# A change to a kernel

A Trainium2 kernel in raw Bass. Each change is traced through the code before it is run; then its result is given, and at the end why.

## The inputs

From the reference program:

~~~python
kernel_name = 'mk_seq_postln_d1_jaxref_r8_c23313'
_drawn_inputs = setup_inputs
def setup_inputs(seed: int=0):
    np.random.seed(seed)
    _w = jnp.asarray
    def _L0_attn_setup():
        import math
        import jax, jax.numpy as jnp
        import numpy as np
        B, C, D = (4, 256, 128)
        DQ = DV = 64
        H = 16
        key = jax.random.key(seed)
        kx, kq, kk, kv, kw = jax.random.split(key, 5)
        x = jax.random.normal(kx, (B, C, D), dtype=jnp.float32)
        Q = jax.random.normal(kq, (DQ, D, H), dtype=jnp.float32) / math.sqrt(D)
        K = jax.random.normal(kk, (DQ, D, H), dtype=jnp.float32) / math.sqrt(D)
        V = jax.random.normal(kv, (DV, D, H), dtype=jnp.float32) / math.sqrt(D)
        W = jax.random.normal(kw, (D, DV, H), dtype=jnp.float32) / math.sqrt(DV)
        return {'x': x, 'Q': Q, 'K': K, 'V': V, 'W': W}
    _L0_attn_in = _L0_attn_setup()
    def _L0_ffn_setup():
        import jax, jax.numpy as jnp
        import numpy as np
        B, T, C, H, E, K = (4, 128, 128, 512, 8, 2)
        key = jax.random.key(seed)
        ks = jax.random.split(key, 5)
        scale = 0.02
        return {'x': jax.random.normal(ks[0], (B, T, C), dtype=jnp.float32), 'Wg': jax.random.normal(ks[1], (C, E), dtype=jnp.float32) * scale, 'W1': jax.random.normal(ks[2], (E, C, H), dtype=jnp.float32) * scale, 'W3': jax.random.normal(ks[3], (E, C, H), dtype=jnp.float32) * scale, 'W2': jax.random.normal(ks[4], (E, H, C), dtype=jnp.float32) * scale}
    _L0_ffn_in = _L0_ffn_setup()
    _d = {'L0_attn_x': _L0_attn_in['x'], 'L0_attn_Q': _L0_attn_in['Q'], 'L0_attn_K': _L0_attn_in['K'], 'L0_attn_V': _L0_attn_in['V'], 'L0_attn_W': _L0_attn_in['W'], 'L0_ffn_Wg': _L0_ffn_in['Wg'], 'L0_ffn_W1': _L0_ffn_in['W1'], 'L0_ffn_W3': _L0_ffn_in['W3'], 'L0_ffn_W2': _L0_ffn_in['W2']}
    _x0 = _d['L0_attn_x']
    _d['L0_attn_x'] = jax.random.normal(jax.random.fold_in(jax.random.key(seed), 1), (32, 256, 128), dtype=_x0.dtype)
    del _x0
    return _d
def setup_inputs(seed=0):
    import zlib
    import numpy as np
    out = dict(_drawn_inputs(seed))
    spreads = {}
    factors = {'L0_attn_Q': 8.0,
     'L0_attn_K': 8.0,
     'L0_ffn_Wg': 7.786,
     'L0_ffn_W1': 6.866,
     'L0_ffn_W3': 6.826,
     'L0_ffn_W2': 6.834}
    for name, (base, spread) in spreads.items():
        noise = np.random.default_rng([zlib.crc32(name.encode()), seed]).standard_normal(out[name].shape)
        drawn = base * np.exp(spread * noise) if base else spread * noise
        out[name] = jnp.asarray(drawn.astype(out[name].dtype))
    for name, factor in factors.items():
        out[name] = (out[name] * factor).astype(out[name].dtype)
    return out
~~~

## The kernel

This version passes the check below. Parts that the changes do not touch are left out, as marked.

~~~python
from contextlib import ExitStack
import concourse.bass as bass
from concourse import mybir
F32 = mybir.dt.float32
F32R = mybir.dt.float32r
BF16 = mybir.dt.bfloat16
I32 = mybir.dt.int32
U32 = mybir.dt.uint32
ALU = mybir.AluOpType
ACT = mybir.ActivationFunctionType
AX = mybir.AxisListType
P = 128
BIG = 1.0e30
EPS = 1e-05
def wait_alone(eng, met, *waits):
    waits = [(s, c if isinstance(c, int) else eng.to_reg(c)) for s, c in waits]
    eng.wait_ge(met, 1)
    for s, c in waits:
        if not isinstance(c, int) or c > 0:
            eng.wait_ge(s, c)
def attention_phase(nc, ctx, keep, xT, x, wq, wk, wv, wz, wg, w1, w3, w2, x1_dram, slot_list):
    NB, C, D = x.shape
    N = NB * C
    E = wg.shape[1]
    F = w1.shape[2]
    GROUPS = 2 * (C // P) * 2
    H, HD = 16, 64
    NP = H // 2
    CHOOSE, ASSIGN, SCATTER = NP - 2, NP, NP
    U_LAG = 2
    UC = 8
    TC = C // P
    TRIPS = NB // 2
    SCALE = 1.0 / P
    RAW = 8
    REGION = N
    def sb(name, shape, dt=F32):
        return ctx.enter_context(nc.sbuf_tensor(name, shape, dt))
    def sem(name):
        return ctx.enter_context(nc.semaphore(name))
# ... lines 41 to 77 left out
    slot_f = sb("slot_f", [P, GROUPS])
    slot_u = sb("slot_u", [P, GROUPS], U32)
    entry = sb("entry", [P, GROUPS, 3], U32)
    entry_step = sb("entry_step", [P, GROUPS, 2], I32)
    blank = keep["w2"][:].rearrange("p e f -> p (e f)")[:, 0:slot_list.shape[0] // P * 3].bitcast(U32).rearrange("p (r w) -> p r w", w=3)
    region_i = sb("region_i", [P, E], I32)
    table = keep["table"]
    TILES = table.shape[2]
    region_f = sb("region_f", [P, E])
    used = sb("used", [P, E])
    used_i = sb("used_i", [P, E], I32)
    tiles_i = sb("tiles_i", [P, E], I32)
    tiles = sb("tiles", [P, E])
    upto = [sb(f"upto{i}", [P, E]) for i in range(2)]
    jump = sb("jump", [P, E])
    tile_i = sb("tile_i", [P, TILES], I32)
    tile_n = sb("tile_n", [P, TILES])
    past, past_j = (w_raw[:].rearrange("p a b -> p (a b)")[:, n * TILES * E:(n + 1) * TILES * E]
                    .rearrange("p (t e) -> p t e", e=E) for n in range(2))
    expert_f = sb("expert_f", [P, TILES])
    row_f = sb("row_f", [P, TILES])
    row_g = sb("row_g", [P, TILES])
    tri = sb("tri", [P, P], BF16)
    ones_b = sb("ones_b", [P, P], BF16)
    x1_cen = [sb(f"x1_cen{i}", [P, TC, D]) for i in range(2)]
    neghalf = sb("neghalf", [P, TC])
    eps = sb("eps", [P, TC])
    ident = keep["ident"]
    mask = sb("mask", [P, 2 * P])
    S = [ctx.enter_context(nc.psum_tensor(f"psS{i}", [P, 1024], F32)) for i in range(2)]
    T = ctx.enter_context(nc.psum_tensor("psT", [P, 512], F32))
    Z = [ctx.enter_context(nc.psum_tensor(f"psZ{i}", [P, 512], F32)) for i in range(2)]
    M = ctx.enter_context(nc.psum_tensor("psM", [P, 512], F32))
    WQK = [S[n // 2][:, n % 2 * 512:n % 2 * 512 + 512] for n in range(4)]
    WVZ = [T[:], Z[0][:], Z[1][:], M[:]]
    SCORES = [[(h * C, C), (2 * C + h * P, P)] for h in range(2)]
    BLOCKS = [[(2 * C + h * P, h * C, 0, 0), (h * C, h * C + P, 0, 1), (h * C + P, 2 * C + h * P, 1, 1)] for h in range(2)]
# ... lines 115 to 118 left out
    w_ready = sem("w_ready")
    consts = sem("consts")
    xt_landed = [sem(f"xt_landed{i}") for i in range(2)]
    xr_landed = [sem(f"xr_landed{i}") for i in range(2)]
# ... lines 123 to 148 left out
    lg_ready = sem("lg_ready")
    wg_landed = sem("wg_landed")
    route_step = sem("route_step")
    onehot_ready = sem("onehot_ready")
    gap_ready = sem("gap_ready")
    egap_ready = sem("egap_ready")
    prefix_done = sem("prefix_done")
    place_ready = sem("place_ready")
    entry_ready = sem("entry_ready")
    entry_next = sem("entry_next")
    table_step = sem("table_step")
    blank_ready = sem("blank_ready")
    lists_written = sem("lists_written")
    route_init = sem("route_init")
    f_landed = [sem(f"f_landed{i}") for i in range(RAW)]
    w2_landed = sem("w2_landed")
    f_hi_done = sem("f_hi_done")
    f_ready = sem("f_ready")
    x1_stored = [sem(f"x1_stored{i}") for i in range(2)]
    block = ctx.enter_context(nc.Block())
    def wait(eng, s, count):
        if not isinstance(count, int) or count > 0:
            eng.wait_ge(s, count)
    w_hi, w_lo, count = keep["w_hi"], keep["w_lo"], keep["count"]
    pieces = [(m, e) for m in range(2) for e in range(E)]
    def raw_piece(n):
        n %= RAW
        return w_raw[:, n // 2, (n % 2) * F:(n % 2 + 1) * F]
    class At:
        def __init__(self, i, k, first, last):
            self.i, self.k, self.first, self.last = i, k, first, last
            self.kb, self.hp = k // NP, k % NP
        def pair(self, off):
            return self.i * (2 * NP) + (self.k + off)
        def has(self, off):
            return (not self.first or self.k + off >= 0) and (not self.last or self.k + off < 2 * NP)
        def batch(self, off):
            return self.i * 2 + (self.kb + off)
        def has_batch(self, off):
            return (not self.first or self.kb + off >= 0) and (not self.last or self.kb + off < 2)
        def u_piece(self):
            off = 1 if self.hp >= U_LAG else 0
            if self.has_batch(off) and not (self.first and self.kb + off == 0):
                return off, (self.hp - U_LAG) % UC
            return None
        def has_route(self, hp):
            return self.k % (2 * NP) == hp and not (self.first and self.k < 2 * NP)
        def trip(self):
            return self.i + (self.k // (2 * NP) - 1)
        def hp_of(self, off):
            return (self.k + off) % NP
        def par(self, off):
            return (self.k + off) % 2
        def bpar(self, off):
            return (self.kb + off) % 2
    def trips(eng, step, tail):
        for k in range(2 * NP):
            step(At(0, k, True, False))
        with eng.Fori(1, TRIPS - 1) as i:
            for k in range(2 * NP):
                step(At(i, k, False, False))
        for k in range(2 * NP + tail):
            step(At(TRIPS - 1, k, False, True))
    DRAIN = 2 * NP
    @block.sync
    def _(sp):
        def load_xT(b, j):
            sp.dma_start(xT_raw[j][:], xT[bass.ds(b, 1)].rearrange("b p c -> p (b c)")).then_inc(xt_landed[j], 16)
        load_xT(0, 0)
        for dst, w in ((wk_raw, wk), (wq_raw, wq)):
            sp.dma_start(dst, w).then_inc(wqk_landed, 16)
        for dst, w in ((wv_raw, wv), (wz_raw, wz)):
            sp.dma_start(dst, w).then_inc(wvz_landed, 16)
        def load_x(b, j):
            sp.dma_start(x_res[j][:], x[bass.ds(b, 1)].rearrange("b (t p) d -> p (b t) d", p=P)).then_inc(xr_landed[j], 16)
        def step(at):
            if at.hp != 0:
                return
            if at.has_batch(2):
                wait(sp, xt_split, at.batch(1))
                load_xT(at.batch(2), at.bpar(2))
            if at.has_batch(-1):
                wait(sp, x1_ready, at.batch(0))
                sp.dma_start(x1_dram[bass.ds(at.batch(-1), 1)].rearrange("b (t p) d -> p (b t) d", p=P),
                             x1_cur[at.bpar(-1)][:]).then_inc(x1_stored[at.bpar(-1)], 16)
            if at.has_batch(1):
                wait(sp, r_ready, at.batch(0))
                load_x(at.batch(1), at.bpar(1))
        load_x(0, 0)
        load_xT(1, 1)
        sp.dma_start(wg_sb[:], wg).then_inc(wg_landed, 16)
        trips(sp, step, 1 + NP)
        for j in range(2):
            sp.wait_ge(x1_stored[j], 16 * TRIPS)
    @block.gpsimd
    def _(pool):
        nc.gpsimd.memset(ident[:], 0.0).then_inc(consts, 1)
        nc.gpsimd.memset(mask[:], 0.0).then_inc(consts, 1)
        nc.gpsimd.memset(tri[:], 1.0).then_inc(consts, 1)
        nc.gpsimd.memset(ones_b[:], 1.0).then_inc(consts, 1)
        nc.gpsimd.memset(neghalf[:], -0.5).then_inc(consts, 1)
        nc.gpsimd.memset(eps[:], EPS).then_inc(consts, 1)
        pool.wait_ge(consts, 6)
        nc.gpsimd.affine_select(out=ident[:], in_=ident[:], compare_op=ALU.not_equal, fill=1.0, base=0,
                                pattern=[[-1, P]], channel_multiplier=1).then_inc(consts, 1)
        nc.gpsimd.affine_select(out=mask[:, P:], in_=mask[:, P:], compare_op=ALU.is_ge, fill=BIG, base=0,
                                pattern=[[-1, P]], channel_multiplier=1).then_inc(consts, 1)
        nc.gpsimd.affine_select(out=tri[:], in_=tri[:], compare_op=ALU.is_gt, fill=0.0, base=0,
                                pattern=[[1, P]], channel_multiplier=-1).then_inc(consts, 1)
        rows = slot_list.shape[0] // P
        nc.gpsimd.memset(blank, 0).then_inc(blank_ready, 1)
        pool.wait_ge(blank_ready, 1)
        nc.gpsimd.iota(blank[:, :, 1], pattern=[[1, rows]], base=2 * N, channel_multiplier=rows).then_inc(blank_ready, 1)
        pool.wait_ge(blank_ready, 2)
        pool.dma_start(slot_list.rearrange("(p r) w -> p r w", r=rows), blank).then_inc(lists_written, 16)
        for w, choice in ((0, 0), (1, N)):
            nc.gpsimd.iota(entry[:, :, w].bitcast(I32), pattern=[[P, GROUPS // 2], [choice, 2]], base=-P * GROUPS // 2,
                           channel_multiplier=1).then_inc(route_init, 1)
        nc.gpsimd.iota(entry_step[:], pattern=[[0, GROUPS * 2]], base=P * GROUPS // 2, channel_multiplier=0).then_inc(route_init, 1)
        nc.gpsimd.iota(desc_i[:], pattern=[[0, GROUPS // 2], [-1, E]], base=E, channel_multiplier=0).then_inc(route_init, 1)
        nc.gpsimd.iota(region_i[:], pattern=[[REGION, E]], base=0, channel_multiplier=0).then_inc(route_init, 1)
        nc.gpsimd.iota(tile_i[:], pattern=[[1, TILES]], base=0, channel_multiplier=0).then_inc(route_init, 1)
        def load_piece(n):
            m, e = pieces[n]
            pool.dma_start(raw_piece(n), (w1, w3)[m][e]).then_inc(f_landed[n % RAW], 16)
        def split_piece(n):
            m, e = pieces[n]
            pool.wait_ge(f_hi_done, n + 1)
            nc.gpsimd.tensor_tensor(w_lo[m][:, e], raw_piece(n), w_hi[m][:, e].bitcast(F32), ALU.subtract).then_inc(f_ready, 1)
            if n + RAW < len(pieces):
                pool.wait_ge(f_ready, n + 1)
                load_piece(n + RAW)
        def written(t, g):
            return t * (GROUPS * 16) + (g + 1) * 16
        def advance(t):
            pool.wait_ge(lists_written, written(t, 0))
            places = entry[:, :, 0:2].bitcast(I32)
            nc.gpsimd.tensor_tensor(places, places, entry_step[:], ALU.add).then_inc(entry_next, 1)
        def scatter(t, g):
            wait_alone(pool, consts, (entry_ready, t + 1), (lists_written, written(t, g)))
            nc.gpsimd.indirect_dma_start(out=slot_list, out_offset=bass.IndirectOffsetOnAxis(ap=slot_u[:, g:g + 1], axis=0),
                                         in_=entry[:, g], in_offset=None).then_inc(lists_written, 16)
        def scale(at):
            n = at.pair(0)
            j = at.par(0)
            pool.wait_ge(rinv_done, n + 1)
            for c, (o, w) in enumerate(SCORES[0]):
                p = p_sb[j][:, o:o + 2 * w].rearrange("p (h k) -> p h k", h=2)
                last = nc.gpsimd.tensor_tensor(p, p, rinv[j][:, :, c:c + 1].to_broadcast([P, 2, w]), ALU.mult)
            last.then_inc(p_scaled, 1)
        def split(b, j, n_trip):
            pool.wait_ge(xt_landed[j], n_trip)
            wait(pool, scores_done, (b - 1) * NP)
            wait(pool, u_done, (b - 1) * UC)
            pool.wait_ge(xt_hi_done, b + 1)
            nc.gpsimd.tensor_tensor(xT_lo[j][:], xT_raw[j][:], xT_hi[j][:].bitcast(F32), ALU.subtract).then_inc(xt_split, 1)
        def step(at):
            if at.first and 2 * at.k < len(pieces):
                for n in (2 * at.k, 2 * at.k + 1):
                    split_piece(n)
            if at.has(0):
                scale(at)
            if at.has_route(CHOOSE):
                advance(at.trip())
            if at.k % (2 * NP) >= SCATTER and at.has_route(at.k % (2 * NP)):
                scatter(at.trip(), at.k % (2 * NP) - SCATTER)
            if at.hp == NP - 1 and at.has_batch(2):
                split(at.batch(2), at.bpar(2), (at.i + (at.kb + 2) // 2) * 16 + 16)
            if at.hp == 2 and at.has_batch(-1):
                j = at.bpar(-1)
                b = at.batch(-1)
                wait(pool, stats_done, b + 1)
                if not (at.first and at.kb < 3):
                    wait(pool, x1_stored[j], at.i * 16 + ((at.kb - 1) // 2) * 16)
                nc.gpsimd.tensor_tensor(veps[j][:], mv[j][:, :, 1], eps[:], ALU.add).then_inc(veps_done, 1)
                pool.wait_ge(veps_done, b + 1)
                nc.gpsimd.tensor_tensor(rstd[j][:], veps[j][:], neghalf[:], ALU.pow).then_inc(rstd_done, 1)
                pool.wait_ge(rstd_done, b + 1)
                nc.gpsimd.tensor_tensor(x1_cen[j][:], r_sb[j][:], mv[j][:, :, 0:1].to_broadcast([P, TC, D]),
                                        ALU.subtract).then_inc(cen_done, 1)
                pool.wait_ge(cen_done, b + 1)
                nc.gpsimd.tensor_tensor(x1_cur[j][:], x1_cen[j][:], rstd[j][:].unsqueeze(2).to_broadcast([P, TC, D]),
                                        ALU.mult).then_inc(x1_ready, 1)
        for n in range(RAW):
            load_piece(n)
        split(0, 0, 16)
        split(1, 1, 16)
        pool.wait_ge(lists_written, 16)
        for e in range(E):
            pool.dma_start(keep["w2"][:, e].rearrange("p (a c) -> p a c", c=D),
                           w2[e].rearrange("(a p) c -> p a c", p=P)).then_inc(w2_landed, 16)
        pool.wait_ge(w2_landed, 16 * E)
        trips(pool, step, DRAIN)
        pool.wait_ge(lists_written, written(TRIPS, 0))
    @block.scalar
    def _(act):
        def w_high(ready, products, hi, scale):
            act.wait_ge(ready, 1)
            for q, product in enumerate(products):
                nc.scalar.activation(hi[:, q * 512:q * 512 + 512], product, ACT.Copy, scale=scale).then_inc(w_hi_done, 1)
        def t_high(at, off):
            n = at.pair(off)
            act.wait_ge(t_done, n + 1)
            wait(act, scores_done, n - 1)
            nc.scalar.activation(t_hi[at.par(off)][:], T[:], ACT.Copy).then_inc(t_hi_done, 1)
        def xt_high(b, j, n_trip):
            act.wait_ge(xt_landed[j], n_trip)
            wait(act, scores_done, (b - 1) * NP)
            wait(act, u_done, (b - 1) * UC)
            nc.scalar.activation(xT_hi[j][:], xT_raw[j][:], ACT.Copy).then_inc(xt_hi_done, 1)
        def u_copy(b, j, c):
            act.wait_ge(u_done, b * UC + (c + 1))
            if c == 0:
                wait(act, z_step, (b - 1) * NP)
            t, quarter = c % 2, c // 2
            nc.scalar.activation(u_sb[j][:, t, quarter * 512:quarter * 512 + 512], M[:], ACT.Copy).then_inc(u_evac, 1)
        def step(at):
            if at.has(1):
                t_high(at, 1)
            if at.has(0):
                n = at.pair(0)
                j = at.par(0)
                wait(act, pT_done, n - 1)
                wait(act, rinv_done, n - 1)
                for c in range(2):
                    act.wait_ge(max_done, n * 4 + (c * 2 + 2))
                    for h in range(2):
                        o, w = SCORES[h][c]
                        nc.scalar.activation(p_sb[j][:, o:o + w], S[j][:, o:o + w], ACT.Exp, bias=nmax[j][:, h, c:c + 1],
                                             scale=-1.0, accum_out=rsum[j][:, h, c:c + 1]).then_inc(p_ready, 1)
            if at.first and 2 * at.k < len(pieces):
                for n in (2 * at.k, 2 * at.k + 1):
                    m, e = pieces[n]
                    act.wait_ge(f_landed[n % RAW], n // RAW * 16 + 16)
                    nc.scalar.activation(w_hi[m][:, e], raw_piece(n), ACT.Copy).then_inc(f_hi_done, 1)
            if at.hp == 4 and at.has_batch(-1):
                act.wait_ge(x1T_done, at.batch(0))
                wait(act, logits_done, at.batch(-1))
                nc.scalar.activation(x1T_sb[:], Z[at.bpar(-1)][:, 0:C], ACT.Copy).then_inc(x1T_evac, 1)
            if at.has_route(CHOOSE):
                act.wait_ge(gap_ready, at.trip() + 1)
                wait(act, entry_ready, at.trip())
                nc.scalar.activation(egap[:], gap[:], ACT.Exp).then_inc(egap_ready, 1)
            if at.hp == NP - 1 and at.has_batch(2):
                xt_high(at.batch(2), at.bpar(2), (at.i + (at.kb + 2) // 2) * 16 + 16)
            if at.u_piece():
                off, c = at.u_piece()
                u_copy(at.batch(off), at.bpar(off), c)
# ... lines 397 to 405 left out
    def _(dve):
        def w_low(products, hi, lo, scale, before):
            for q, product in enumerate(products):
                cols = slice(q * 512, q * 512 + 512)
                dve.wait_ge(w_hi_done, before + q + 1)
                nc.vector.scalar_tensor_tensor(out=lo[:, cols], in0=product, scalar=scale, in1=hi[:, cols].bitcast(F32),
                                               op0=ALU.mult, op1=ALU.subtract).then_inc(w_ready, 1)
        def t_low(at, off):
            j = at.par(off)
            dve.wait_ge(t_hi_done, at.pair(off + 1))
            nc.vector.tensor_tensor(t_lo[j][:], T[:], t_hi[j][:].bitcast(F32), ALU.subtract).then_inc(t_split, 1)
        w_low(WQK, wqk_hi, wqk_lo, -SCALE, 0)
        w_low(WVZ, wvz_hi, wvz_lo, 1.0 / H, 4)
        def step(at):
            if at.has(0):
                n = at.pair(0)
                j = at.par(0)
                wait_alone(dve, consts, (scores_done, n + 1), (p_ready, (n - 1) * 4))
                for c in range(2):
                    for h in range(2):
                        o, w = SCORES[h][c]
                        s_ap = S[j][:, o:o + w]
                        nc.vector.tensor_tensor_reduce(out=s_ap, in0=s_ap, in1=mask[:, 2 * P - w:], scale=1.0, scalar=3.0e38,
                                                       op0=ALU.add, op1=ALU.min, accum_out=nmax[j][:, h, c:c + 1]).then_inc(max_done, 1)
            if at.has(1):
                t_low(at, 1)
            if at.has(-1):
                n = at.pair(-1)
                j = at.par(-1)
                dve.wait_ge(pT_done, n + 1)
                wait(dve, z_step, n - 1)
                nc.vector.tensor_copy(pT_sb[j][:], S[j][:, 0:3 * C]).then_inc(pT_evac, 1)
            if at.has(0):
                n = at.pair(0)
                j = at.par(0)
                dve.wait_ge(p_ready, n * 4 + 4)
                wait(dve, p_scaled, n - 1)
                nc.vector.reciprocal(rinv[j][:], rsum[j][:]).then_inc(rinv_done, 1)
            if at.hp == 2 and at.has_batch(-1):
                b, j = at.batch(-1), at.bpar(-1)
                dve.wait_ge(z_step, at.batch(0) * NP)
                dve.wait_ge(xr_landed[j], (at.i + (at.kb - 1) // 2) * 16 + 16)
                wait(dve, x1_ready, b - 1)
                nc.vector.tensor_tensor(r_sb[j][:], Z[j][:, 0:TC * D].rearrange("p (t d) -> p t d", t=TC), x_res[j][:],
                                        ALU.add).then_inc(r_ready, 1)
                dve.wait_ge(r_ready, b + 1)
                for t in range(TC):
                    last = nc.vector.bn_stats(stats[j][:, t], r_sb[j][:, t])
                last.then_inc(bn_done, 1)
                wait_alone(dve, consts, (bn_done, b + 1))
                for t in range(TC):
                    last = nc.vector.bn_aggr(mv[j][:, t], stats[j][:, t])
                last.then_inc(stats_done, 1)
            if at.hp == 5 and at.has_batch(-1):
                jt = at.bpar(-1) * TC
                dve.wait_ge(logits_done, at.batch(0))
                nc.vector.tensor_copy(lg[:, jt:jt + TC], Z[at.bpar(-1)][:, 0:TC * E].rearrange("p (t e) -> p t e", e=E)).then_inc(lg_ready, 1)
            if at.has_route(CHOOSE):
                choose(at.trip())
            if at.has_route(ASSIGN):
                assign(at.trip(), Z[at.bpar(0)])
        T4 = GROUPS // 2
        STEPS = 16
        def choose(t):
            n = [0]
            def link(ins):
                n[0] += 1
                ins.then_inc(route_step, 1)
                dve.wait_ge(route_step, t * STEPS + n[0])
# ... lines 475 to 490 left out
        def assign(t, prefix):
            n = [11]
            def link(ins):
                n[0] += 1
                ins.then_inc(route_step, 1)
                dve.wait_ge(route_step, t * STEPS + n[0])
# ... lines 497 to 500 left out
            link(nc.vector.tensor_tensor(place[:], place[:], onehot[:].rearrange("p t c e -> p (t c) e"), ALU.mult))
            nc.vector.tensor_tensor(count[:], count[:], counts[:, GROUPS], ALU.add).then_inc(place_ready, 1)
            link(nc.vector.tensor_reduce(slot_f[:], place[:], AX.X, ALU.add))
            nc.vector.tensor_copy(slot_u[:], slot_f[:])
            dve.wait_ge(egap_ready, t + 1)
            link(nc.vector.tensor_scalar(egap1[:], egap[:], 1.0, None, ALU.add))
            w = entry[:].rearrange("p (t c) w -> p t c w", c=2)[:, :, :, 2].bitcast(F32)
            link(nc.vector.reciprocal(w[:, :, 0], egap1[:]))
            nc.vector.tensor_tensor(w[:, :, 1], w[:, :, 0], egap[:], ALU.mult).then_inc(entry_ready, 1)
            assert n[0] == STEPS
        def make_table():
            n = [0]
            def link(ins):
                n[0] += 1
                ins.then_inc(table_step, 1)
                dve.wait_ge(table_step, n[0])
            dve.wait_ge(place_ready, TRIPS)
            dve.wait_ge(f_ready, len(pieces))
            link(nc.vector.tensor_copy(region_f[:], region_i[:]))
            link(nc.vector.tensor_tensor(used[:], count[:], region_f[:], ALU.subtract))
            link(nc.vector.tensor_scalar(used_i[:], used[:], float(P - 1), None, ALU.add))
            link(nc.vector.tensor_scalar(tiles_i[:], used_i[:], P.bit_length() - 1, None, ALU.logical_shift_right))
            link(nc.vector.tensor_copy(tiles[:], tiles_i[:]))
            link(nc.vector.tensor_copy(upto[0][:], tiles[:]))
            for k, d in enumerate((1, 2, 4)):
                a, b = upto[k % 2], upto[(k + 1) % 2]
                nc.vector.tensor_copy(b[:, 0:d], a[:, 0:d])
                link(nc.vector.tensor_tensor(b[:, d:E], a[:, d:E], a[:, 0:E - d], ALU.add))
            total = upto[1]
            link(nc.vector.tensor_scalar(jump[:], tiles[:], -float(P), float(REGION), ALU.mult, ALU.add))
            link(nc.vector.tensor_copy(tile_n[:], tile_i[:]))
            link(nc.vector.tensor_tensor(past[:], tile_n[:].unsqueeze(2).to_broadcast([P, TILES, E]),
                                         total[:].unsqueeze(1).to_broadcast([P, TILES, E]), ALU.is_ge))
            nc.vector.tensor_reduce(expert_f[:], past[:], AX.X, ALU.add)
            link(nc.vector.tensor_tensor(past_j[:], past[:], jump[:].unsqueeze(1).to_broadcast([P, TILES, E]), ALU.mult))
            link(nc.vector.tensor_reduce(row_f[:], past_j[:], AX.X, ALU.add))
            link(nc.vector.scalar_tensor_tensor(out=row_g[:], in0=tile_n[:], scalar=float(P), in1=row_f[:], op0=ALU.mult, op1=ALU.add))
            nc.vector.tensor_scalar(table[:, 0], row_g[:], float(E * REGION), None, ALU.min)
            nc.vector.tensor_scalar(table[:, 1], expert_f[:], float(E - 1), None, ALU.min)
        dve.wait_ge(route_init, 6)
        nc.vector.tensor_copy(desc[:], desc_i[:]).then_inc(route_init, 1)
        nc.vector.tensor_copy(count[:], region_i[:]).then_inc(route_init, 1)
        dve.wait_ge(route_init, 8)
        t_low(At(0, 0, True, False), 0)
        trips(dve, step, DRAIN)
        make_table()
    @block.tensor
    def _(pe):
        def project(at, off):
            n = at.pair(off)
            cols = slice(at.hp_of(off) * P, at.hp_of(off) * P + P)
            b_off = (at.k + off) // NP - at.kb
            if at.hp_of(off) == 0:
# ... lines 554 to 556 left out
            for h in range(2):
                out = T[:, h * C:h * C + C]
                cols = slice((2 * at.hp_of(off) + h) * D, (2 * at.hp_of(off) + h + 1) * D)
                nc.tensor.matmul(out, wqk_hi[:, cols], xT_hi[j][:], start=True, stop=False)
                nc.tensor.matmul(out, wqk_hi[:, cols], xT_lo[j][:], start=False, stop=False)
# ... lines 562 to 603 left out
        def u_chunk(b, j, c):
# ... lines 605 to 610 left out
            nc.tensor.matmul(M[:], xT_lo[j][:, rows], wvz_hi[:, cols], start=False, stop=False)
            nc.tensor.matmul(M[:], xT_hi[j][:, rows], wvz_lo[:, cols], start=False, stop=True).then_inc(u_done, 1)
        def step(at):
            if at.has(0):
                scores(at)
            if at.has(1):
                project(at, 1)
            b, hp = at.batch(0), at.hp
            aux = Z[at.bpar(-1)]
            if hp == 4 and at.has_batch(-1):
                pe.wait_ge(x1_ready, b)
                j = at.bpar(-1)
                for t in range(TC):
                    last = nc.tensor.transpose(aux[:, t * P:t * P + P], x1_cur[j][:, t], ident[:])
                last.then_inc(x1T_done, 1)
            if hp == 5 and at.has_batch(-1):
                pe.wait_ge(x1T_evac, b)
                for t in range(TC):
                    last = nc.tensor.matmul(aux[:, t * E:t * E + E], x1T_sb[:, t * P:t * P + P], wg_sb[:], start=True, stop=True)
                last.then_inc(logits_done, 1)
            if at.has_route(ASSIGN):
                pe.wait_ge(onehot_ready, at.trip() + 1)
                aux = Z[at.bpar(0)]
                oh = onehot_b[:].rearrange("p t c e -> p (t c) e")
                nc.tensor.matmul(aux[:, 0:GROUPS * E], tri[:], oh.rearrange("p g e -> p (g e)"), start=True, stop=False,
                                 skip_group_check=True)
                for g in range(GROUPS):
                    last = nc.tensor.matmul(aux[:, (g + 1) * E:(GROUPS + 1) * E].rearrange("p (g e) -> p g e", e=E), ones_b[:],
                                            oh[:, g:g + 1].to_broadcast([P, GROUPS - g, E]), start=False,
                                            stop=(g == GROUPS - 1), skip_group_check=True)
                last.then_inc(prefix_done, 1)
            if at.has(-1):
                transpose_p(at, -1)
            if at.has(-2):
                values(at, -2)
            if at.u_piece():
                off, c = at.u_piece()
                u_chunk(at.batch(off), at.bpar(off), c)
        pe.wait_ge(consts, 9)
        for landed, done, products, left, right in ((wqk_landed, wqk_done, WQK, wk_raw, wq_raw),
                                                    (wvz_landed, wvz_done, WVZ, wv_raw, wz_raw)):
# ... lines 652 to 661 left out
def experts_phase(nc, ctx, keep, x1, slot_list, y, x1_all):
# ... lines 663 to 665 left out
    table, ident = keep["table"], keep["ident"]
    E, F = w1_hi.shape[1:]
    N = x1.shape[0] * x1.shape[1]
    D = x1.shape[2]
    A = F // P
    REGION = N
    RING = 8
    LAG = 5
    TILES = table.shape[2]
    TRIP = 2 * RING
    TRIPS = (TILES + RING) // TRIP
    assert TRIPS * TRIP == TILES + RING
    def sb(name, shape, dt=F32):
        return ctx.enter_context(nc.sbuf_tensor(name, shape, dt))
    def ps(name):
        return ctx.enter_context(nc.psum_tensor(name, [P, 512], F32))
    def sem(name):
        return ctx.enter_context(nc.semaphore(name))
    entry = [sb(f"slots{i}", [P, 3], U32) for i in range(RING)]
    xg = [sb(f"xg{i}", [P, D]) for i in range(RING)]
    xg_hi = [sb(f"xg_hi{i}", [P, P], F32R) for i in range(RING)]
    xg_lo = [sb(f"xg_lo{i}", [P, P], F32R) for i in range(RING)]
    gate = [sb(f"gate{i}", [P, F]) for i in range(2)]
    hid = [sb(f"hid{i}", [P, F]) for i in range(2)]
    hidT_sb = [sb(f"hidT_sb{i}", [P, F]) for i in range(2)]
    y_sb = [sb(f"y_sb{i}", [P, D]) for i in range(RING)]
    H1 = [ps(f"psH1{i}") for i in range(2)]
    H3 = [ps(f"psH3{i}") for i in range(2)]
    XT, HT, YO = ps("psXT"), ps("psHT"), ps("psYO")
    one = sb("one", [P, 1])
    one_silu = sb("one_silu", [P, 1])
    consts = sem("consts2")
    silu_loaded = sem("silu_loaded")
    x1_landed = sem("x1_landed")
    slots_landed = [sem(f"slots_landed{i}") for i in range(RING)]
    x_gathered = [sem(f"x_gathered{i}") for i in range(RING)]
    xT_done = sem("xT_done")
    xT_hi_done = sem("xT_hi_done")
    xT_split = sem("xT_split")
    up_done = sem("up_done")
    gate_done = sem("gate_done")
    hid_ready = sem("hid_ready")
    hidT_done = sem("hidT_done")
    hidT_evac = sem("hidT_evac")
    down_done = sem("down_done")
    y_ready = sem("y_ready")
    y_stored = sem("y_stored")
    block = ctx.enter_context(nc.Block())
    def wait(eng, s, value):
        if not isinstance(value, int) or value > 0:
            eng.wait_ge(s, value)
    class At:
        def __init__(self, i, k, first, last):
            self.i, self.k, self.first, self.last = i, k, first, last
        def tile(self, off):
            return self.i * TRIP + (self.k + off - RING)
        def has(self, off):
            return (not self.first or self.k + off >= RING) and (not self.last or self.k + off < TRIP)
        def ring(self, off, n=RING):
            return (self.k + off) % n
        def use(self, off):
            return self.i * 2 + ((self.k + off) // RING - 1)
    def trips(eng, step, tail=RING):
        for k in range(RING, TRIP):
            step(At(0, k, True, False))
        for k in range(TRIP):
            step(At(1, k, False, False))
        with eng.Fori(2, TRIPS - 1) as i:
            for k in range(TRIP):
                step(At(i, k, False, False))
        for k in range(TRIP + tail):
            step(At(TRIPS - 1, k, False, True))
    @block.sync
    def _(sp):
        def load_slots(at, off):
            r = at.ring(off)
            wait(sp, y_stored, (at.tile(off) - RING + 1) * 16)
            row = sp.value_load(table[0:1, 0, bass.ds(at.tile(off), 1)], min_val=0, max_val=E * REGION)
            sp.dma_start(entry[r][:], slot_list[bass.ds(row, P)]).then_inc(slots_landed[r], 16)
        trips(sp, lambda at: at.has(0) and load_slots(at, 0), 0)
        x1_tiles = x1.rearrange("b (t p) d -> p (b t) d", p=P)
        quarter = N // P // 4
        for n in range(4):
            part = slice(n * quarter, (n + 1) * quarter)
            sp.dma_start(x1_all[:, part], x1_tiles[:, part]).then_inc(x1_landed, 16)
        sp.wait_ge(x1_landed, 16 * 4)
    @block.gpsimd
    def _(pool):
        nc.gpsimd.memset(one[:], 1.0).then_inc(consts, 1)
        pool.wait_ge(consts, 1)
        def step(at):
            if at.has(-LAG):
                r = at.ring(-LAG)
                wait_alone(pool, consts, (y_ready, at.tile(1 - LAG)), (y_stored, at.tile(-LAG) * 16))
                nc.gpsimd.indirect_dma_start(out=y, out_offset=bass.IndirectOffsetOnAxis(ap=entry[r][:, 1:2], axis=0),
                                             in_=y_sb[r][:], in_offset=None).then_inc(y_stored, 16)
            if at.has(0):
                r = at.ring(0)
                wait_alone(pool, consts, (slots_landed[r], at.use(0) * 16 + 16), (xT_done, at.tile(0) - RING + 1))
                nc.gpsimd.indirect_dma_start(out=xg[r][:], out_offset=None, in_=x1.rearrange("b c d -> (b c) d"),
                                             in_offset=bass.IndirectOffsetOnAxis(ap=entry[r][:, 0:1], axis=0)
                                             ).then_inc(x_gathered[r], 16)
        trips(pool, step)
        pool.wait_ge(y_stored, TILES * 16)
    @block.scalar
    def _(act):
        def x_high(at, off):
            act.wait_ge(xT_done, at.tile(off + 1))
            wait(act, up_done, at.tile(off) - RING + 1)
            nc.scalar.activation(xg_hi[at.ring(off)][:], XT[:, 0:P], ACT.Copy).then_inc(xT_hi_done, 1)
        def step(at):
            if at.has(1):
                x_high(at, 1)
            if at.has(0):
                j = at.ring(0, 2)
                act.wait_ge(up_done, at.tile(1))
                wait(act, hid_ready, at.tile(-1))
                nc.scalar.activation(gate[j][:], H1[j][:], ACT.Silu).then_inc(gate_done, 1)
            if at.has(-2):
                act.wait_ge(down_done, at.tile(-1))
                wait(act, y_stored, (at.tile(-2) - RING + 1) * 16)
                r = at.ring(-2)
                nc.scalar.activation(y_sb[r][:], YO[:, 0:D], ACT.Copy, scale=entry[r][:, 2:3].bitcast(F32)).then_inc(y_ready, 1)
            if at.has(-1):
                j = at.ring(-1, 2)
                act.wait_ge(hidT_done, at.tile(0))
                wait(act, down_done, at.tile(-2))
                nc.scalar.activation(hidT_sb[j][:], HT[:], ACT.Copy).then_inc(hidT_evac, 1)
        act.wait_ge(consts, 1)
        nc.scalar.activation(one_silu[:], one[:], ACT.Silu).then_inc(silu_loaded, 1)
        x_high(At(0, RING, True, False), 0)
        trips(act, step)
    @block.vector
    def _(dve):
        def x_low(at, off):
            r = at.ring(off)
            dve.wait_ge(xT_hi_done, at.tile(off + 1))
            nc.vector.tensor_tensor(xg_lo[r][:], XT[:, 0:P], xg_hi[r][:].bitcast(F32), ALU.subtract).then_inc(xT_split, 1)
        def step(at):
            if at.has(1):
                x_low(at, 1)
            if at.has(0):
                j = at.ring(0, 2)
                dve.wait_ge(gate_done, at.tile(1))
                wait(dve, hidT_done, at.tile(-1))
                nc.vector.tensor_tensor(hid[j][:], H3[j][:], gate[j][:], ALU.mult).then_inc(hid_ready, 1)
        x_low(At(0, RING, True, False), 0)
        trips(dve, step)
    @block.tensor
    def _(pe):
        def transpose_x(at, off):
            r = at.ring(off)
            pe.wait_ge(x_gathered[r], at.use(off) * 16 + 16)
            wait(pe, xT_split, at.tile(off))
            nc.tensor.transpose(XT[:, 0:P], xg[r][:], ident[:]).then_inc(xT_done, 1)
        def expert(at, off):
            return pe.value_load(table[0:1, 1, bass.ds(at.tile(off), 1)], min_val=0, max_val=E - 1)
        def up(at, e):
            j, r = at.ring(0, 2), at.ring(0)
            e = bass.ds(e, 1)
            pe.wait_ge(xT_split, at.tile(1))
            wait(pe, hid_ready, at.tile(-1))
            for out, hi, lo in ((H1[j], w1_hi, w1_lo), (H3[j], w3_hi, w3_lo)):
                w_h, w_l = (w[:, e].rearrange("p e f -> p (e f)") for w in (hi, lo))
                nc.tensor.matmul(out[:], xg_hi[r][:], w_h, start=True, stop=False)
                nc.tensor.matmul(out[:], xg_lo[r][:], w_h, start=False, stop=False)
                last = nc.tensor.matmul(out[:], xg_hi[r][:], w_l, start=False, stop=True)
            last.then_inc(up_done, 1)
        def transpose_hid(at, off):
            j = at.ring(off, 2)
            pe.wait_ge(hid_ready, at.tile(off + 1))
            wait(pe, hidT_evac, at.tile(off))
            for a in range(A):
                last = nc.tensor.transpose(HT[:, a * P:a * P + P], hid[j][:, a * P:a * P + P], ident[:])
            last.then_inc(hidT_done, 1)
        def down(at, off, e):
            j = at.ring(off, 2)
            e = bass.ds(e, 1)
            pe.wait_ge(hidT_evac, at.tile(off + 1))
            wait(pe, y_ready, at.tile(off))
            w = w2[:, e].rearrange("p e f -> p (e f)")
            for a in range(A):
                last = nc.tensor.matmul(YO[:, 0:D], hidT_sb[j][:, a * P:a * P + P], w[:, a * D:a * D + D],
                                        start=(a == 0), stop=(a == A - 1))
            last.then_inc(down_done, 1)
        experts = {}
        def step(at):
            if at.k == 0:
                experts.clear()
                for off in (-2, -1):
                    if at.has(off):
                        experts[off] = expert(at, off)
            if at.has(0):
                experts[at.k] = expert(at, 0)
                up(at, experts[at.k])
            if at.has(1):
                transpose_x(at, 1)
            if at.has(-2):
                down(at, -2, experts[at.k - 2])
            if at.has(-1):
                transpose_hid(at, -1)
        transpose_x(At(0, RING, True, False), 0)
        trips(pe, step)
def finish_phase(nc, ctx, x1_all, y, out):
    NB, C, D = out.shape
    N = NB * C
    TB = 4
    STEPS = N // (P * TB)
    def sb(name, shape, dt=F32):
        return ctx.enter_context(nc.sbuf_tensor(name, shape, dt))
    def sem(name):
        return ctx.enter_context(nc.semaphore(name))
    R = 4
# ... lines 879 to 890 left out
    consts = sem("consts3")
# ... lines 892 to 901 left out
    block = ctx.enter_context(nc.Block())
    def rows(a, n):
        return a[n * P * TB:(n + 1) * P * TB].rearrange("(t p) d -> p t d", p=P)
    of = out.rearrange("b c d -> (b c) d")
    @block.sync
    def _(sp):
        for n in range(STEPS):
            r = n % R
            if n >= R:
                sp.wait_ge(sum2, n - R + 1)
            sp.dma_start(ya[r][:], rows(y, n)).then_inc(landed[r], 16)
            sp.dma_start(yb[r][:], rows(y[N:2 * N], n)).then_inc(landed[r], 16)
    @block.vector
    def _(dve):
        def shift(n):
            r = n % R
            dve.wait_ge(rs_done, n + 1)
            nc.vector.scalar_tensor_tensor(out=nm[r][:], in0=mv[r][:, :, 0], scalar=-1.0, in1=rs[r][:], op0=ALU.mult,
                                           op1=ALU.mult).then_inc(nm_done, 1)
        for n in range(STEPS):
            r = n % R
            dve.wait_ge(sum1, n + 1)
            if n >= R:
                dve.wait_ge(o_ready, n - R + 1)
            nc.vector.tensor_tensor(s2[r][:], s1[r][:], yb[r][:], ALU.add).then_inc(sum2, 1)
            dve.wait_ge(sum2, n + 1)
            for t in range(TB):
                last = nc.vector.bn_stats(st[r][:, t], s2[r][:, t])
            last.then_inc(st_done, 1)
            dve.wait_ge(st_done, n + 1)
            for t in range(TB):
                last = nc.vector.bn_aggr(mv[r][:, t], st[r][:, t])
            last.then_inc(mv_done, 1)
            if n:
                shift(n - 1)
        shift(STEPS - 1)
    @block.gpsimd
    def _(pool):
        nc.gpsimd.memset(neghalf[:], -0.5).then_inc(consts, 1)
        nc.gpsimd.memset(eps[:], EPS).then_inc(consts, 1)
        pool.wait_ge(consts, 2)
        def first_sum(n):
            r = n % R
            pool.wait_ge(landed[r], n // R * 32 + 32)
            if n >= R:
                pool.wait_ge(sum2, n - R + 1)
            nc.gpsimd.tensor_tensor(s1[r][:], x1_all[:, n * TB:(n + 1) * TB], ya[r][:], ALU.add).then_inc(sum1, 1)
        first_sum(0)
        for n in range(STEPS):
            r = n % R
            if n + 1 < STEPS:
                first_sum(n + 1)
            pool.wait_ge(mv_done, n + 1)
            nc.gpsimd.tensor_tensor(ve[r][:], mv[r][:, :, 1], eps[:], ALU.add).then_inc(ve_done, 1)
            pool.wait_ge(ve_done, n + 1)
            nc.gpsimd.tensor_tensor(rs[r][:], ve[r][:], neghalf[:], ALU.pow).then_inc(rs_done, 1)
    @block.scalar
    def _(act):
        for n in range(STEPS):
            r = n % R
            act.wait_ge(nm_done, n + 1)
            if n >= R:
                act.wait_ge(stored[r], n // R * 16)
            for t in range(TB):
                last = nc.scalar.activation(o[r][:, t], s2[r][:, t], ACT.Identity, bias=nm[r][:, t:t + 1], scale=rs[r][:, t:t + 1])
            last.then_inc(o_ready, 1)
            act.wait_ge(o_ready, n + 1)
            act.dma_start(rows(of, n), o[r][:]).then_inc(stored[r], 16)
        for r in range(R):
            act.wait_ge(stored[r], (STEPS - 1 - r) // R * 16 + 16)
def program(nc, xT, x, wq, wk, wv, wz, wg, w1, w3, w2, out):
    NB, C, D = x.shape
    N = NB * C
    E, _, F = w1.shape
    x1 = nc.dram_tensor("x1", [NB, C, D], F32).ap()
    slot_list = nc.dram_tensor("slot_list", [E * N + P, 3], U32).ap()
    y = nc.dram_tensor("y", [2 * N + E * N + P, D], F32).ap()
    with ExitStack() as ctx:
        def sb(name, shape, dt=F32):
            return ctx.enter_context(nc.sbuf_tensor(name, shape, dt))
        keep = {
            "w_hi": [sb(f"f{n}_hi", [P, E, F], F32R) for n in range(2)],
            "w_lo": [sb(f"f{n}_lo", [P, E, F], F32R) for n in range(2)],
            "w2": sb("f2", [P, E, F]),
            "count": sb("count", [P, E]),
            "ident": sb("ident", [P, P]),
            "table": sb("table", [P, 2, 2 * N // P + E], I32),
        }
        with ExitStack() as inner:
            attention_phase(nc, inner, keep, xT, x, wq, wk, wv, wz, wg, w1, w3, w2, x1, slot_list)
        x1_all = sb("x1_all", [P, N // P, D])
        with ExitStack() as inner:
            experts_phase(nc, inner, keep, x1, slot_list, y, x1_all)
        with ExitStack() as inner:
            finish_phase(nc, inner, x1_all, y, out)
def kernel(**inputs):
# ... lines 998 to 1016 left out
    for name, a in lay.items():
        a = _np.ascontiguousarray(a)
        arrays[f"in_{name}"] = a
        args.append(nc.dram_tensor(f"in_{name}", a.shape, _mybir.dt.from_np(a.dtype), kind="ExternalInput").ap())
    out = nc.dram_tensor("out_0", x.shape, _mybir.dt.float32, kind="ExternalOutput").ap()
# ... lines 1022 to 1025 left out
~~~

## The check

Each version is built for the chip and then run in the instruction-level simulator with its race detector on. The run must end, and the outputs must be finite and agree with the reference within bounds. A version can fail by a data race, a semaphore race, a deadlock, NaN or inf, wrong values, a read of memory that it has not written, or a refusal by the build. The simulator fills memory that was never written with NaN and refuses most reads of bytes that still belong to an earlier tile.

## Change 1, to the kernel above

~~~diff
--- before.py
+++ after.py
@@ -96,7 +96,6 @@
                     .rearrange("p (t e) -> p t e", e=E) for n in range(2))
     expert_f = sb("expert_f", [P, TILES])
     row_f = sb("row_f", [P, TILES])
-    row_g = sb("row_g", [P, TILES])
     tri = sb("tri", [P, P], BF16)
     ones_b = sb("ones_b", [P, P], BF16)
     x1_cen = [sb(f"x1_cen{i}", [P, TC, D]) for i in range(2)]
@@ -158,7 +157,7 @@
     entry_next = sem("entry_next")
     table_step = sem("table_step")
     blank_ready = sem("blank_ready")
-    lists_written = sem("lists_written")
+    lists_written = [sem(f"lists_written{g}") for g in range(GROUPS)]
     route_init = sem("route_init")
     f_landed = [sem(f"f_landed{i}") for i in range(RAW)]
     w2_landed = sem("w2_landed")
@@ -260,7 +259,9 @@
         pool.wait_ge(blank_ready, 1)
         nc.gpsimd.iota(blank[:, :, 1], pattern=[[1, rows]], base=2 * N, channel_multiplier=rows).then_inc(blank_ready, 1)
         pool.wait_ge(blank_ready, 2)
-        pool.dma_start(slot_list.rearrange("(p r) w -> p r w", r=rows), blank).then_inc(lists_written, 16)
+        for g in range(GROUPS):
+            part = slice(g * rows // GROUPS, (g + 1) * rows // GROUPS)
+            pool.dma_start(slot_list.rearrange("(p r) w -> p r w", r=rows)[:, part], blank[:, part]).then_inc(lists_written[g], 16)
         for w, choice in ((0, 0), (1, N)):
             nc.gpsimd.iota(entry[:, :, w].bitcast(I32), pattern=[[P, GROUPS // 2], [choice, 2]], base=-P * GROUPS // 2,
                            channel_multiplier=1).then_inc(route_init, 1)
@@ -278,16 +279,15 @@
             if n + RAW < len(pieces):
                 pool.wait_ge(f_ready, n + 1)
                 load_piece(n + RAW)
-        def written(t, g):
-            return t * (GROUPS * 16) + (g + 1) * 16
         def advance(t):
-            pool.wait_ge(lists_written, written(t, 0))
+            for g in range(GROUPS):
+                pool.wait_ge(lists_written[g], t * 16 + 16)
             places = entry[:, :, 0:2].bitcast(I32)
             nc.gpsimd.tensor_tensor(places, places, entry_step[:], ALU.add).then_inc(entry_next, 1)
         def scatter(t, g):
-            wait_alone(pool, consts, (entry_ready, t + 1), (lists_written, written(t, g)))
+            wait_alone(pool, consts, (entry_ready, t + 1))
             nc.gpsimd.indirect_dma_start(out=slot_list, out_offset=bass.IndirectOffsetOnAxis(ap=slot_u[:, g:g + 1], axis=0),
-                                         in_=entry[:, g], in_offset=None).then_inc(lists_written, 16)
+                                         in_=entry[:, g], in_offset=None).then_inc(lists_written[g], 16)
         def scale(at):
             n = at.pair(0)
             j = at.par(0)
@@ -333,13 +333,15 @@
             load_piece(n)
         split(0, 0, 16)
         split(1, 1, 16)
-        pool.wait_ge(lists_written, 16)
+        for g in range(GROUPS):
+            pool.wait_ge(lists_written[g], 16)
         for e in range(E):
             pool.dma_start(keep["w2"][:, e].rearrange("p (a c) -> p a c", c=D),
                            w2[e].rearrange("(a p) c -> p a c", p=P)).then_inc(w2_landed, 16)
         pool.wait_ge(w2_landed, 16 * E)
         trips(pool, step, DRAIN)
-        pool.wait_ge(lists_written, written(TRIPS, 0))
+        for g in range(GROUPS):
+            pool.wait_ge(lists_written[g], TRIPS * 16 + 16)
     @block.scalar
     def _(act):
         def w_high(ready, products, hi, scale):
@@ -534,8 +536,7 @@
             nc.vector.tensor_reduce(expert_f[:], past[:], AX.X, ALU.add)
             link(nc.vector.tensor_tensor(past_j[:], past[:], jump[:].unsqueeze(1).to_broadcast([P, TILES, E]), ALU.mult))
             link(nc.vector.tensor_reduce(row_f[:], past_j[:], AX.X, ALU.add))
-            link(nc.vector.scalar_tensor_tensor(out=row_g[:], in0=tile_n[:], scalar=float(P), in1=row_f[:], op0=ALU.mult, op1=ALU.add))
-            nc.vector.tensor_scalar(table[:, 0], row_g[:], float(E * REGION), None, ALU.min)
+            nc.vector.scalar_tensor_tensor(out=table[:, 0], in0=tile_n[:], scalar=float(P), in1=row_f[:], op0=ALU.mult, op1=ALU.add)
             nc.vector.tensor_scalar(table[:, 1], expert_f[:], float(E - 1), None, ALU.min)
         dve.wait_ge(route_init, 6)
         nc.vector.tensor_copy(desc[:], desc_i[:]).then_inc(route_init, 1)
@@ -709,7 +710,7 @@
     hidT_evac = sem("hidT_evac")
     down_done = sem("down_done")
     y_ready = sem("y_ready")
-    y_stored = sem("y_stored")
+    y_stored = [sem(f"y_stored{i}") for i in range(RING)]
     block = ctx.enter_context(nc.Block())
     def wait(eng, s, value):
         if not isinstance(value, int) or value > 0:
@@ -739,8 +740,8 @@
     def _(sp):
         def load_slots(at, off):
             r = at.ring(off)
-            wait(sp, y_stored, (at.tile(off) - RING + 1) * 16)
-            row = sp.value_load(table[0:1, 0, bass.ds(at.tile(off), 1)], min_val=0, max_val=E * REGION)
+            wait(sp, y_stored[r], at.use(off) * 16)
+            row = sp.value_load(table[0:1, 0, bass.ds(at.tile(off), 1)], min_val=0, max_val=E * (REGION + P) - P)
             sp.dma_start(entry[r][:], slot_list[bass.ds(row, P)]).then_inc(slots_landed[r], 16)
         trips(sp, lambda at: at.has(0) and load_slots(at, 0), 0)
         x1_tiles = x1.rearrange("b (t p) d -> p (b t) d", p=P)
@@ -756,9 +757,9 @@
         def step(at):
             if at.has(-LAG):
                 r = at.ring(-LAG)
-                wait_alone(pool, consts, (y_ready, at.tile(1 - LAG)), (y_stored, at.tile(-LAG) * 16))
+                wait_alone(pool, consts, (y_ready, at.tile(1 - LAG)))
                 nc.gpsimd.indirect_dma_start(out=y, out_offset=bass.IndirectOffsetOnAxis(ap=entry[r][:, 1:2], axis=0),
-                                             in_=y_sb[r][:], in_offset=None).then_inc(y_stored, 16)
+                                             in_=y_sb[r][:], in_offset=None).then_inc(y_stored[r], 16)
             if at.has(0):
                 r = at.ring(0)
                 wait_alone(pool, consts, (slots_landed[r], at.use(0) * 16 + 16), (xT_done, at.tile(0) - RING + 1))
@@ -766,7 +767,8 @@
                                              in_offset=bass.IndirectOffsetOnAxis(ap=entry[r][:, 0:1], axis=0)
                                              ).then_inc(x_gathered[r], 16)
         trips(pool, step)
-        pool.wait_ge(y_stored, TILES * 16)
+        for r in range(RING):
+            pool.wait_ge(y_stored[r], TILES // RING * 16)
     @block.scalar
     def _(act):
         def x_high(at, off):
@@ -783,8 +785,8 @@
                 nc.scalar.activation(gate[j][:], H1[j][:], ACT.Silu).then_inc(gate_done, 1)
             if at.has(-2):
                 act.wait_ge(down_done, at.tile(-1))
-                wait(act, y_stored, (at.tile(-2) - RING + 1) * 16)
                 r = at.ring(-2)
+                wait(act, y_stored[r], at.use(-2) * 16)
                 nc.scalar.activation(y_sb[r][:], YO[:, 0:D], ACT.Copy, scale=entry[r][:, 2:3].bitcast(F32)).then_inc(y_ready, 1)
             if at.has(-1):
                 j = at.ring(-1, 2)
@@ -974,8 +976,8 @@
     N = NB * C
     E, _, F = w1.shape
     x1 = nc.dram_tensor("x1", [NB, C, D], F32).ap()
-    slot_list = nc.dram_tensor("slot_list", [E * N + P, 3], U32).ap()
-    y = nc.dram_tensor("y", [2 * N + E * N + P, D], F32).ap()
+    slot_list = nc.dram_tensor("slot_list", [E * (N + P), 3], U32).ap()
+    y = nc.dram_tensor("y", [2 * N + E * (N + P), D], F32).ap()
     with ExitStack() as ctx:
         def sb(name, shape, dt=F32):
             return ctx.enter_context(nc.sbuf_tensor(name, shape, dt))
~~~

### Trace

Step 1. The hunks, in order.
- `row_g` (SBUF, P x TILES) is removed.
- `lists_written` becomes GROUPS semaphores.
- The blank fill of `slot_list` becomes GROUPS DMAs, each over a slice of `rows`.
- `written` goes. `advance` waits on every group at `t * 16 + 16`; `scatter` loses its wait on the previous scatter and increments `lists_written[g]`.
- The two other pool waits, before the w2 loads and at the end, become loops.
- `make_table` writes `table[:, 0]` straight from `scalar_tensor_tensor`, without the min against `E * REGION`.
- `y_stored` becomes RING semaphores, with waits in `load_slots`, the pool step, the pool end and the scalar step. `max_val` grows.
- DRAM `slot_list` and `y` grow to `E * (N + P)` slot rows.

Step 2. Constants. `x` is [32, 256, 128], so N = 8192, P = 128, E = 8, GROUPS = 8, and attention TRIPS = 16. `table` has 2 * 8192 / 128 + 8 = 136 entries per row. `slot_list` has 8 * 8320 = 66560 rows, `rows` = 520, and 520 * 128 = 66560 exactly. `blank` takes 520 * 3 = 1560 words of the E * F = 4096 words of w2, so it fits. SBUF does not grow.

Step 3. Do the eight blank DMAs cover everything? `slice(g * rows // GROUPS, ...)` gives 0:65, 65:130, up to 455:520. No row is missed and none overlaps. The iota writes 2N + 520p + r into word 1, which is 2N plus the slot's row under "(p r)". Both blank writers are waited for by `pool.wait_ge(blank_ready, 2)`. The w2 loads overwrite these SBUF bytes. Before them the pool waits each `lists_written[g]` at 16, and the Trainium skill says the full 16 means all data landed. Each semaphore carries one DMA at that time. All eight source reads are finished before w2 arrives.

Step 4. Attention counts. After the fill each semaphore is 16. Scatter (0, g) takes it to 32 and scatter (15, g) to 16 * 17 = 272. `advance(0)` waits 16, `advance(7)` waits 128, `advance(15)` waits 256, and the end waits `TRIPS * 16 + 16` = 272. Can two increments on one semaphore be in flight together? Scatter (t+1, g) follows `advance(t+1)` in pool program order, and that waits for t * 16 + 32 on every g, which is scatter (t, g) complete. One increment is outstanding per semaphore at a time, so no wait has an ambiguous source.

Step 5. Buffers read by the scatters in flight: `entry[:, g]` and `slot_u[:, g:g + 1]`. The pool's rewrite of words 0 and 1 is the `places` add, after all eight waits. DVE rewrites `slot_u` and word 2 in the next `assign`; the wait ordering that is in the omitted lines of choose or assign, presumably through `entry_next`. `entry_next` still fires only after all scatters of the earlier trip, the same guarantee as the old count t * 128 + 16. The signal's strength is unchanged, so whatever hidden line consumes it gets the same ordering.

Step 6. Eight scatters of one trip now run unordered on DRAM `slot_list`; the skill says that DMAs on one queue are not ordered. Do they hit the same rows? `place` comes from a running prefix plus `count`, which starts at 8192e and is advanced by the totals. Each (token, choice) gets its own slot; an expert receives at most N = 8192 rows, so regions do not spill. The prefix lines are partly left out, but the sum over triangular and all-ones matmuls gives distinct ranks. Across trips `advance` orders them, and the fill is ordered by the waits in step 3. Disjoint addresses do not conflict; a detector that charged the whole `slot_list` per scatter would object, and that is unknown from the lines.

Step 7. Does dropping the min push a row out of bounds? For n at or beyond the total, all eight experts are past: row = 128n + 8 * 8192 - 128 * total = 65536 + 128 * (n - total). Entries number 16384, so total is at least 128; n is at most 135. The largest row is 65536 + 896 = 66432. `max_val` = 8 * 8320 - 128 = 66432, and `slot_list[bass.ds(row, P)]` ends at 66560. It fits exactly. For live tiles the row lies inside the expert's region as before.

Step 8. The new instruction's operands: `tile_n` and `row_f` are F32 in SBUF, output I32 in SBUF, values below 2^24, so conversion is exact. The old `tensor_scalar` also wrote I32 from F32. `row_f` is linked, so its write is complete before the read. `expert_f` is unlinked, but two linked instructions follow before `table[:, 1]` reads it. `table_step` has no total to assert. Nothing else names `row_g` in printed lines.

Step 9. `y` rows. Padding tiles past the total now have distinct slots 65536 to 66559, which the fill wrote as token 0, destination 2N + slot, weight 0. The largest destination is 16384 + 66559 = 82943, and `y` has 82944 rows. Formerly the spare tiles all clamped to the same rows, so their y scatters shared destinations. Now each tile's 128 destinations are its own: real ones are n or N + n once each, padding ones are 2N + slot once each. Unordered y scatters therefore write disjoint rows.

Step 10. Expert counts. Tile n uses ring n % 8, and `use` is n // 8. Tile 0: `use` 0, wait skipped. Trip 1, k = 0: tile 8, `use(0)` = 2 + 0 - 1 = 1, SP waits `y_stored[0]` at 16, tile 0's scatter. For the scalar engine at the same k, tile(-2) = 6 and `use(-2)` = 2 + (-1 - 1) = 0, skipped, correct for ring 6. Trip 4, k = 3: tile 59, `use` 7, ring 3, wait 112, which is seven scatters of tiles 3 to 51. Last trip i = 8, k = 15: tile 135, `use` 16, ring 7, wait 256. The end waits 136 // 8 * 16 = 272 on each ring, 17 scatters, with no remainder.

Step 11. Is reuse safe with narrower waits? `entry[r]` is read by tile n's gather, the scalar scale and the y scatter. The scatter waits `y_ready` at n + 1, which follows the scale and, through transposes and matmuls, the gather; its completion frees the slot. `y_sb[r]` is rewritten only after `y_stored[r]` reaches 16 * use. The next scatter on ring r needs the y_ready behind that wait, so increments on a semaphore are ordered.

Step 12. Deadlock? Every new wait is a subset of the old completion set, and in its `y_stored[r]` waits tile n depends on tile n - 8. Semaphores grow by seven in each phase, and the phases' stacks close; the 256 on the core, of which some are reserved, are not reached in the printed part, with lines 123 to 148 unseen. The finish phase reads `y` after the pool's last waits.

Step 13. Weighing: no fault is met. The riskiest new access is the unordered y scatter of tiles past the total, closed by the y size `2 * N + E * (N + P)` together with the unclamped row formula, which gives disjoint rows. The residual doubt is how the detector sees concurrent indirect writes. The forecast is a pass.

Verdict before the run: it passes the check (chance of passing: 83 in 100).

### Result

The version passed the check.

## Why change 1 passed

A near version failed with a data race:

~~~text
RaceCondition: Single-core race (core 0)
WRITE(y) without proper synchronization with prior op WRITE(y) that updates y_stored5 to 272, but this WRITE only waited on y_stored5 >= 256. Both are SDMA packets (numbered per (queue, engine) ring, over the whole run, in the order their producers registered them): prior is packet #429 on SWDGE queue 0 (qPoolDynamic) engine 0; current is packet #430 on SWDGE queue 0 (qPoolDynamic) engine 0: same ring (engine 0), but no packet from #429 up to (not including) #430 carries DMB or WB, and a bit on the later packet itself orders nothing before it. Remedy: DMB or WB on the earlier packet (or one be [cut]
[cut]
~~~

From that version to this one:

~~~diff
--- before.py
+++ after.py
@@ -97,5 +97,4 @@
     expert_f = sb("expert_f", [P, TILES])
     row_f = sb("row_f", [P, TILES])
-    row_g = sb("row_g", [P, TILES])
     tri = sb("tri", [P, P], BF16)
     ones_b = sb("ones_b", [P, P], BF16)
@@ -538,6 +537,5 @@
             link(nc.vector.tensor_tensor(past_j[:], past[:], jump[:].unsqueeze(1).to_broadcast([P, TILES, E]), ALU.mult))
             link(nc.vector.tensor_reduce(row_f[:], past_j[:], AX.X, ALU.add))
-            link(nc.vector.scalar_tensor_tensor(out=row_g[:], in0=tile_n[:], scalar=float(P), in1=row_f[:], op0=ALU.mult, op1=ALU.add))
-            nc.vector.tensor_scalar(table[:, 0], row_g[:], float(E * REGION), None, ALU.min)
+            nc.vector.scalar_tensor_tensor(out=table[:, 0], in0=tile_n[:], scalar=float(P), in1=row_f[:], op0=ALU.mult, op1=ALU.add)
             nc.vector.tensor_scalar(table[:, 1], expert_f[:], float(E - 1), None, ALU.min)
         dve.wait_ge(route_init, 6)
@@ -744,5 +742,5 @@
             r = at.ring(off)
             wait(sp, y_stored[r], at.use(off) * 16)
-            row = sp.value_load(table[0:1, 0, bass.ds(at.tile(off), 1)], min_val=0, max_val=E * REGION)
+            row = sp.value_load(table[0:1, 0, bass.ds(at.tile(off), 1)], min_val=0, max_val=E * (REGION + P) - P)
             sp.dma_start(entry[r][:], slot_list[bass.ds(row, P)]).then_inc(slots_landed[r], 16)
         trips(sp, lambda at: at.has(0) and load_slots(at, 0), 0)
@@ -979,6 +977,6 @@
     E, _, F = w1.shape
     x1 = nc.dram_tensor("x1", [NB, C, D], F32).ap()
-    slot_list = nc.dram_tensor("slot_list", [E * N + P, 3], U32).ap()
-    y = nc.dram_tensor("y", [2 * N + E * N + P, D], F32).ap()
+    slot_list = nc.dram_tensor("slot_list", [E * (N + P), 3], U32).ap()
+    y = nc.dram_tensor("y", [2 * N + E * (N + P), D], F32).ap()
     with ExitStack() as ctx:
         def sb(name, shape, dt=F32):
~~~

The change removes the wait that ordered one y scatter behind the one before it: `(y_stored, at.tile(-LAG) * 16)`. In the kernel before the change, that wait kept spare tiles safe even though `float(E * REGION), None, ALU.min` sent every tile at or past the total to rows 65536 to 65663. Those tiles then carried the same 128 destinations.

The near version has per-ring semaphores but keeps the clamp. Its message reports a WRITE(y) unordered with a prior WRITE(y) that takes `y_stored5` to 272. That is ring 5's seventeenth scatter, tile 133. The later write is likely tile 134's, also spare; the message does not name the tile.

Here `table[:, 0]` takes 128n + `row_f` unclamped, so a spare tile starts at 65536 + 128 * (n - total). The total is at least 128 and n at most 135, so the last start is 66432, which equals `max_val`. `E * (N + P)` = 66560 rows hold it, and the largest y row, 82943, fits in 82944. The fill gives each slot its own destination, so the unordered scatters write disjoint rows.

The rule comes from the message, which asks for order between writes it finds in conflict, and from the Trainium skill's DMA page, under which one queue does not order two DMAs.

The trace in hindsight. The forecast was right. Step 9 decided it, with step 7's bounds: the old clamp made spare tiles share destinations, the new rows do not.

Step 1 is false in listing the pool step among the places with waits on the new `y_stored` semaphores: the diff deletes that wait, and the pool step now only increments `y_stored[r]`.

Step 12 is false in "Semaphores grow by seven in each phase": seven are added in `attention_phase` and seven in `experts_phase`, none in `finish_phase`.

Step 5 ("presumably through `entry_next`") and step 6 (distinct ranks) rest partly on left-out lines of choose and assign. Step 12 leaves the semaphore total open; the build accepted it.

The pass settles for the simulator the doubt in steps 6 and 13 about concurrent indirect writes: disjoint scatters into `slot_list` and `y` were not reported. The near run shows that unordered scatters are reported in `y` when the clamp gives them shared destinations. Chip behaviour was not run.

To carry over. When a chain of waits between indirect scatters is split into one semaphore per ring slot, list the destinations of padding tiles as well as live ones, and check that clamped or dump rows are distinct and inside the enlarged tensors.
